# A change to a kernel

A Trainium2 kernel in raw Bass. Each change is traced through the code before it is run; then its result is given, and at the end why.

## The inputs

The reference program's inputs, by name, type and shape:

~~~text
x: float32 [12500, 256]
src: int32 [200000]
dst: int32 [200000]
L0_gnn_W: float32 [256, 512]
L0_gnn_b: float32 [256]
L0_ffn_router_w: float32 [8, 256]
L0_ffn_w1: float32 [8, 256, 256]
L0_ffn_b1: float32 [8, 256]
L0_ffn_w2: float32 [8, 256, 256]
L0_ffn_b2: float32 [8, 256]
~~~

## The kernel

This version passes the check below. Parts that the changes do not touch are left out, as marked.

~~~python
import concourse.bass as bass
from concourse import mybir
from concourse.alu_op_type import AluOpType as ALU
from contextlib import ExitStack
P = 128
N = 12500
D = 256
E = 8
EDGES = 200000
T = (N + P - 1) // P
TAIL = N - (T - 1) * P
NP = T * P
CH = 125
NCH = EDGES // CH
GC = 32
NG = NCH // GC
# ... lines 17 to 21 left out
ND = NG // 2
LAG = 2
IB = ND - LAG
# ... lines 25 to 27 left out
TP = H1 * H2
assert TP >= T
KEY = 16384
B = 7
NB = T // B
G = E * (E - 1) // 2
# ... lines 34 to 37 left out
ROW = D + 4
PADID = NP - 1
# ... lines 40 to 59 stand in the diff
    def start(self, base):
        self.base, self.n = base, 0
    def done(self, instruction):
        instruction.then_inc(self.sem, 1)
# ... lines 64 to 77 stand in the diff
    with ctx:
        def sb(name, shape, dt):
            return ctx.enter_context(nc.sbuf_tensor(name, shape, dt))
        def sem(name):
            return ctx.enter_context(nc.semaphore(name))
        big = sb("big", [P, T * D * 4], u8)
        w1s = [[sb(f"w1s{w}{c}", [P, E, D], f16) for c in range(2)] for w in range(2)]
        w2s = [[sb(f"w2s{w}{c}", [P, E, D], f16) for c in range(2)] for w in range(2)]
# ... lines 86 to 92 stand in the diff
        mv = sb("mv", [P, T, 2], f32)
        rstd = sb("rstd", [P, T], f32)
        nmr = sb("nmr", [P, T], f32)
# ... lines 96 to 102 left out
        std = sb("std", [P, T], f32)
# ... lines 104 to 108 left out
        idents = sb("idents", [P, P], f32)
# ... lines 110 to 129 left out
            def take(self, shape, dt):
                n = SIZE[dt]
                for s in shape[1:]:
                    n *= s
                a = self.base[0:shape[0], self.at:self.at + n].bitcast(dt)
                self.at += (n + 31) // 32 * 32
                assert self.at <= self.size, self.at
                names = "abcdef"[:len(shape) - 1]
                if len(names) > 1:
                    a = a.rearrange(f"p ({' '.join(names)}) -> p {' '.join(names)}",
                                    **{k: s for k, s in zip(names, shape[1:])})
                return a
        xs = Arena(big, T * D * 4).take([P, T, D], f32)
        one = Arena(arena, arena_bytes)
# ... lines 144 to 147 left out
        prep.at = one.at
# ... lines 149 to 156 left out
        weigh = one.take([CH, GC, H1, 2], bf16)
        iota = one.take([P, P, 2], bf16)
# ... lines 159 to 171 stand in the diff
        two = Arena(arena, arena_bytes)
        t32 = Arena(arena, arena_bytes).take([P, 2, B, D], f32)
        er = two.take([P, 2, B, 2 * CH], i32)
        found = two.take([P, B, CH], f32)
# ... lines 176 to 187 stand in the diff
        av, bv, uu, vv, ww = (three.take([P, RG], f32) for _ in range(5))
        pidp = three.take([P, T], bf16)
        hot = three.take([P, PAIRS, G, 2], bf16)
        e2v, dv, rv, is1, is2, w2v, w1a, w2a, w1b, w2b = (three.take([P, T], f32) for _ in range(10))
        placed = three.take([P, PAIRS, G, 2], f32)
        counts = three.take([G, T], f32)
        upto = three.take([G, T], f32)
# ... lines 195 to 218 left out
        xtl = four.take([P, 4, 2 * P], f16)
        h32 = four.take([P, 2, 4 * P], f32)
# ... lines 221 to 227 stand in the diff
        s_late = [sem(f"s_late{i}") for i in range((T - KEPT) // LATE)]
# ... lines 229 to 233 left out
        std_ready, ln_ready, var_ready = sem("std_ready"), sem("ln_ready"), sem("var_ready")
# ... lines 235 to 241 stand in the diff
        cid_ready, scaled = sem("cid_ready"), sem("scaled")
        quot_ready, hi1_ready, linear_high = sem("quot_ready"), sem("hi1_ready"), sem("linear_high")
        er_full = [sem("er_full0"), sem("er_full1")]
        er_used, gat_ready = sem("er_used"), sem("gat_ready")
        consts3_ready = sem("consts3_ready")
# ... lines 247 to 254 stand in the diff
        hot_ready, counts_ready, nt_ready, start_ready = (sem("hot_ready"), sem("counts_ready"), sem("nt_ready"),
# ... lines 256 to 311 left out
        def _(sp):
            def load_x(c):
                sp.dma_start(xs[:, c * x_chunk:(c + 1) * x_chunk, :], tokens(x, c * x_chunk, x_chunk)).then_inc(s_x[c], 16)
            def load_late(c):
                first = KEPT + c * LATE
                n = min(LATE, T - 1 - first)
                sp.dma_start(xs[:, first:first + n, :], tokens(x, first, n)).then_inc(s_late[c], 16)
                if first + n == T - 1:
# ... lines 320 to 334 stand in the diff
            for n in range(3):
                sp.dma_start(brow[n:n + 1, :], bpart[:, n, :]).then_inc(s_brows, 16)
            for c in range(2, len(s_x)):
                load_x(c)
            def load_weight(w, e, k):
                sp.dma_start(wst[:, k, :].rearrange("p (c f) -> p c f", c=2),
                             w[ds(e, 1), :, :].rearrange("e (c k) f -> k (e c) f", k=P)).then_inc(s_wst[k], 16)
# ... lines 342 to 348 stand in the diff
                load_weight(w, e, k)
            sp.wait_ge(keys_ready, 1)
            for q in range(4):
                sp.dma_start(key_part(key_rows, q), keys[q]).then_inc(s_keys, 16)
            sp.wait_ge(wgs_ready, 1)
# ... lines 354 to 374 left out
            sp.dma_start(b2t.rearrange("p e d -> p (e d)"),
                         b2.rearrange("(a e) d -> a (e d)", a=1).broadcast_to([P, E * D])).then_inc(s_b2, 16)
            for n, (first, more) in enumerate(PIECES):
                sp.wait_ge(t_ready, first + more)
                sp.dma_start(tok_rows[first * P:(first + more) * P, 0:D].rearrange("(s p) d -> p s d", p=P),
                             t32[:, n % 2, 0:more, :]).then_inc(rows_stored[n % 2], 16)
            sp.wait_ge(meta_ready, 1)
            sp.dma_start(tok_rows[:, D:ROW].rearrange("(t p) m -> p t m", p=P), meta[:, :, :]).then_inc(meta_stored, 16)
            for k in range(DEPTH):
                sp.wait_ge(out_stored[k], 16 * len(range(k, NT, DEPTH)))
        @block.gpsimd
        def _(pool):
            did = Count(pool, pool_done)
# ... lines 388 to 393 stand in the diff
            gp.memset(onesh, 1.0).then_inc(consts_ready, 1)
            did.done(gp.iota(pow2[:, :].bitcast(f32), [[4, NG]], POW0, 0, allow_small_or_imprecise_dtypes=True))
            gp.memset(eps[:, :], EPS).then_inc(iota_ready, 1)
            gp.iota(nid[:, :], [[P, T]], 0, 1, allow_small_or_imprecise_dtypes=True).then_inc(consts_ready, 1)
# ... lines 398 to 402 left out
            gp.tensor_scalar(pow2[:, :], pow2[:, :].bitcast(f32), float(1 << 23), None, ALU.mult).then_inc(consts_ready, 1)
# ... lines 404 to 472 left out
        def _(act):
            sc = nc.scalar
            def take_groups(d):
                act.wait_ge(onehots_used, 2 * d + 2)
                sums = bank[4][:, 0:2 * TP].bitcast(u16).rearrange("p (g t h) -> p g t h", g=2, h=2)
                for h in range(2):
                    g = 2 * d + h
                    last = sc.activation(vbuf[:, ds(g, 1), :].rearrange("p a t -> p (a t)"), sums[:, h, 0:T, 1], ACT.Copy,
                                         scale=pow2[:, ds(g, 1)].bitcast(f32))
# ... lines 482 to 484 left out
            adid = Count(act, act_done)
# ... lines 486 to 500 left out
            def root(k):
                sc.activation(stdb[:, k, :], sqb[:, k, :], ACT.Sqrt, bias=eps[:, :], scale=1.0 / D).then_inc(std_ready, 1)
            def deviation(p, k):
# ... lines 504 to 510 stand in the diff
                    t = 2 * i + h
                    sc.activation(xn[:, k, h, :], xs[:, ds(t, 1), :].rearrange("p a d -> p (a d)"), ACT.Identity,
                                  bias=nmr[:, ds(t, 1)], scale=rstd[:, ds(t, 1)]).then_inc(xn_ready, 1)
            def take_high(i, k, first):
                act.wait_ge(xt_ready, i + 1)
                if not first:
                    act.wait_ge(g_ready, i - 1)
                sc.activation(xh[:, k, :], bank[k][:, :], ACT.Copy).then_inc(xh_ready, 1)
            def take_low(i, k, first):
                act.wait_ge(rest_ready, i + 1)
                if not first:
                    act.wait_ge(g_ready, i - 1)
                sc.activation(xl[:, k, :], bank[7][:, :], ACT.Copy).then_inc(xl_ready, 1)
            def take_products(i, k, first):
# ... lines 525 to 531 stand in the diff
                    last = sc.activation(ws[0][c][:, ds(e, 1), :].rearrange("p e f -> p (e f)"),
                                         wst[:, k, c * D:(c + 1) * D], ACT.Copy, scale=SCALE)
                last.then_inc(w_high, 1)
            def act_pair(d, k, groups=True, ws=None, e=None):
# ... lines 536 to 556 left out
                if ahead:
                    adid.done(squares(d + 2, k))
                    adid.settle()
# ... lines 560 to 566 stand in the diff
                if ws is not None:
# ... lines 568 to 575 stand in the diff
            means(0)
            adid.done(sums(1, 1))
# ... lines 578 to 581 left out
            adid.settle()
            root(0)
# ... lines 584 to 592 stand in the diff
            for c in range(1, 2 * PA // x_chunk + 1):
# ... lines 594 to 601 left out
            for m in range(E, 2 * E):
# ... lines 603 to 615 stand in the diff
                    flat = b2t.rearrange("p e d -> p (e d)")
                    sc.activation(flat, flat, ACT.Copy, scale=SCALE).then_inc(b2_scaled, 1)
# ... lines 618 to 623 left out
                for s in range(more):
# ... lines 625 to 639 stand in the diff
                    act.wait_ge(on_used, k - 1)
                sc.activation(onval[:, k % 2, 0, :, :, :].rearrange("p t j q -> p (t j q)"),
                              onhi[:, k % 2, :, :, :].rearrange("p t j q -> p (t j q)"), ACT.Copy,
                              scale=pone[:, :]).then_inc(onval_ready, 1)
            act.wait_ge(tab_ready, 1)
            act.wait_ge(b2_scaled, 1)
            def high_tokens(i, u):
                wait_tile(act, xd_ready, i, u, 1)
                wait_tile(act, h_ready, i, u, -3)
                sc.activation(xth[:, u % 4, :], bank[u % 2][:, 0:2 * P], ACT.Copy).then_inc(xth_ready, 1)
# ... lines 650 to 653 left out
            def gelu(i, u, e):
                wait_tile(act, h_ready, i, u, 1)
                wait_tile(act, hl_ready, i, u, -1)
                for x in range(2):
                    for f in range(2):
                        at = (2 * x + f) * P
# ... lines 660 to 662 left out
            def first_bias(i, u, e):
                if not isinstance(i, int) or i > 0:
                    act.wait_ge(out_stored[u], 16 * i)
                sc.activation(ob[:, u, :], b2t[:, ds(e[0], 1), :].rearrange("p a d -> p (a d)"), ACT.Identity,
                              bias=xg[:, u, D + 1:D + 2], scale=xg[:, u, D + 2:D + 3]).then_inc(bias_ready, 1)
# ... lines 668 to 677 left out
        @block.tensor
# ... lines 679 to 684 stand in the diff
                    pe.wait_ge(scaled, d)
                for h in range(2):
                    for c in range(GC):
                        at = (h * GC + c) // 2
# ... lines 689 to 722 stand in the diff
                                  ident[:, :], start=True, stop=True)
                last.then_inc(xt_ready, 1)
            def node_rest(i, k, first=False):
# ... lines 726 to 732 left out
                mm(bank[7][:, :], nidenth[:, :], xh[:, k, :], start=False, stop=True).then_inc(rest_ready, 1)
            def pe_pair(d, k, groups=True):
                known = isinstance(d, int)
                i = d - LAG
                if groups:
                    groups_of_chunks(d)
# ... lines 739 to 749 stand in the diff
                for k in range(2):
                    pe_pair(2 * j + k, k)
            pe_pair(ND - 1, (ND - 1) % 2)
# ... lines 753 to 798 stand in the diff
                first, more = ROUTED[n]
                for t in range(first, first + more):
# ... lines 801 to 857 left out
            def tile_hidden(i, u, parts):
                wait_tile(pe, xtl_ready, i, u, 1)
                wait_tile(pe, gelu_ready, i, u, -1)
                for x in range(2):
                    for f in range(2):
                        at = (2 * x + f) * P
# ... lines 864 to 870 left out
            def tile_out(i, u, parts):
                wait_tile(pe, hl_ready, i, u, 1)
                wait_tile(pe, o_ready, i, u, -1)
                for x in range(2):
                    to = bank[4 + u % 2][:, x * D:(x + 1) * D]
                    n = 0
                    for c in range(2):
                        for a, w in ((hh, 0), (hl, 0), (hh, 1)):
                            at = (2 * x + c) * P
# ... lines 880 to 891 left out
        def _(dve):
            ve = nc.vector
            did = Count(dve, vec_done)
            def step(instruction):
                did.done(instruction)
                did.settle()
            dve.wait_ge(s_src, 16)
            step(ve.tensor_scalar(part, srcs, 7, None, ALU.logical_shift_right))
            ve.tensor_scalar(quot, part, 1.0 / H2, -0.48, ALU.mult, ALU.add).then_inc(quot_ready, 1)
            did.done(ve.scalar_tensor_tensor(lo7, part, -float(P), srcs, ALU.mult, ALU.add))
# ... lines 902 to 913 stand in the diff
                                        wgs[:, 0, :, :].rearrange("p a b -> p (a b)"), ALU.mult, ALU.subtract
# ... lines 915 to 933 left out
            def early_mean(p, k):
                of = ds(2 * p, 2)
                ve.tensor_tensor(nmr[:, of], negm[:, k, :], rstd[:, of], ALU.mult).then_inc(ln_ready, 1)
            def layer_norm(p, k):
                of = ds(2 * p, 2)
# ... lines 939 to 944 left out
            def low_onehots(d, h):
                of = slice(h * GC // 2, (h + 1) * GC // 2)
# ... lines 947 to 957 left out
            def high_products():
                for a in range(H1):
# ... lines 960 to 970 stand in the diff
                ve.tensor_tensor(xl[:, k, :], bank[k][:, :], xh[:, k, :], ALU.subtract).then_inc(xl_ready, 1)
# ... lines 972 to 978 left out
            def edge_step(d, k, base):
                known = isinstance(d, int)
                more = not known or d < ND - 1
# ... lines 982 to 1032 left out
            def node_step(d):
# ... lines 1034 to 1036 left out
                if d + 1 < T // 2:
                    statistics(d + 1, (d + 1) % 2)
                    did.settle()
# ... lines 1040 to 1047 stand in the diff
                if d < T // 2:
                    if d < PA:
# ... lines 1050 to 1054 left out
            dve.wait_ge(scaled, ND)
# ... lines 1056 to 1063 left out
            step(ve.tensor_scalar(field, latest, 8.0 * 293.0, EXP0 * 293.0, ALU.mult, ALU.subtract))
            step(ve.tensor_scalar(field, field, 11, None, ALU.logical_shift_right))
# ... lines 1066 to 1072 stand in the diff
                of = slice(b * B, (b + 1) * B)
                dve.wait_ge(er_full[b % 2], 16 * B * (b // 2 + 1))
# ... lines 1075 to 1087 left out
                ve.tensor_tensor(gat[:, of], wmi, wabs, ALU.add).then_inc(gat_ready, 1)
                for d in steps_left[2 * b + 3:2 * b + 4]:
# ... lines 1090 to 1103 stand in the diff
                step(ve.tensor_reduce(q1[:, of], oh, AX.X, ALU.max))
                step(ve.tensor_tensor(oh, rk, wide(q1), ALU.is_equal))
                step(ve.scalar_tensor_tensor(lg, oh, -1e30, lg, ALU.mult, ALU.add))
                step(ve.tensor_reduce(m2[:, of], lg, AX.X, ALU.max))
                step(ve.tensor_tensor(oh, lg, wide(m2), ALU.is_equal))
                step(ve.tensor_tensor(oh, oh, rk, ALU.mult))
                step(ve.tensor_reduce(q2[:, of], oh, AX.X, ALU.max))
                ve.tensor_tensor(a, q1[:, of], q2[:, of], ALU.max)
                did.done(ve.tensor_tensor(b, q1[:, of], q2[:, of], ALU.min))
                did.settle()
                ve.tensor_scalar(u, a, float(E - 1), None, ALU.add)
                ve.tensor_scalar(v, a, -1.0, float(E), ALU.mult, ALU.add)
                did.done(ve.tensor_tensor(w, a, b, ALU.subtract))
                did.settle()
                step(ve.tensor_tensor(u, u, v, ALU.mult))
                step(ve.scalar_tensor_tensor(pidp[:, of], u, 0.5, w, ALU.mult, ALU.add))
# ... lines 1120 to 1145 stand in the diff
                step(last)
                for s in range(more):
# ... lines 1148 to 1165 stand in the diff
            ve.memset(base, 0.0)
# ... lines 1167 to 1173 stand in the diff
            dve.wait_ge(lexp_ready, 1)
            step(ve.tensor_scalar(dv, e2v, 1.0, SCALE, ALU.add, ALU.mult))
# ... lines 1176 to 1209 left out
            for n, first in enumerate(range(0, PAIRS, BLK)):
                of = slice(first, min(first + BLK, PAIRS))
# ... lines 1212 to 1291 left out
def kernel(x, src, dst, L0_gnn_W, L0_gnn_b, L0_ffn_router_w, L0_ffn_w1, L0_ffn_b1, L0_ffn_w2, L0_ffn_b2):
# ... lines 1293 to 1298 left out
    arrays = {
        "x": np.asarray(x),
# ... lines 1301 to 1307 stand in the diff
        "w2": np.asarray(L0_ffn_w2),
# ... lines 1309 to 1316 left out
~~~

## The check

Each version is built for the chip and then run in the instruction-level simulator with its race detector on. The run must end, and the outputs must be finite and agree with the reference within bounds. A version can fail by a data race, a semaphore race, a deadlock, NaN or inf, wrong values, a read of memory that it has not written, or a refusal by the build. The simulator fills memory that was never written with NaN and refuses most reads of bytes that still belong to an earlier tile.

## Change 1, to the kernel above

~~~diff
--- before.py
+++ after.py
@@ -40,20 +40,17 @@
 DEPTH = 8
 BLK = 9
 PAIRS = T // 2
-LBANK = [2, 3, 6, 7]
-TBANK = [0, 1, 4, 5]
+XC = 3 * E
+AROW = D + E
 PBANK = [4, 5, 0, 1, 6, 7]
 RG = 28
 ROUTED = [(n, min(RG, T - n)) for n in range(0, T, RG)]
 PIECES = [(n, B) for n in range(0, T - B, B)] + [(91, 4), (95, 3)]
-TURNED = [(n, t, min(2, first + more - t)) for n, (first, more) in enumerate(PIECES) for t in range(first, first + more, 2)]
 OB = 7
 SCALE = 64.0
 EPS = 1e-5
 def gathered(n):
     return 16 * sum(PIECES[k][1] for k in range(n % 2, n + 1, 2))
-def turned(t):
-    return sum(at < t for _, at, _ in TURNED)
 class Count:
     def __init__(self, eng, sem):
         self.eng, self.sem, self.base, self.n = eng, sem, 0, 0
@@ -64,14 +61,14 @@
         self.n += 1
     def settle(self):
         self.eng.wait_ge(self.sem, self.base + self.n)
-def gnn_moe(nc, x, src_cols, edge_rows, wg, bg, rw, w1, b1, w2, b2, out):
+def gnn_moe(nc, x, src_cols, edge_rows, wg, wn, bg, bcol, rw, w1, b1, w2, b2, out):
     f32, f16, bf16, i32, u16, u8 = (mybir.dt.float32, mybir.dt.float16, mybir.dt.bfloat16, mybir.dt.int32, mybir.dt.uint16,
                                mybir.dt.uint8)
     ACT = mybir.ActivationFunctionType
     AX = mybir.AxisListType
     ds = bass.ds
     SIZE = {f32: 4, i32: 4, f16: 2, bf16: 2, u16: 2}
-    agg_rows = nc.dram_tensor("agg_rows", [NP + P, D], f32).ap()
+    agg_rows = nc.dram_tensor("agg_rows", [NP + P, AROW], f32).ap()
     tok_rows = nc.dram_tensor("tok_rows", [NP, ROW], f32).ap()
     key_rows = nc.dram_tensor("key_rows", [NCH, 2 * CH], i32).ap()
     ctx = ExitStack()
@@ -86,7 +83,12 @@
         wgs = sb("wgs", [P, 2, 2, 2 * D], f16)
         rws = sb("rws", [P, 2, E], f32)
         b1s = sb("b1s", [P, E, 2], f32)
-        bgs = sb("bgs", [P, D], f32)
+        bgs = sb("bgs", [P, AROW], f32)
+        bcols = sb("bcols", [P, 2], f32)
+        one32 = sb("one32", [P, 1], f32)
+        wxf = sb("wxf", [P, 2, XC], f32)
+        wxs = sb("wxs", [P, 2, 2, XC], f16)
+        rowk = sb("rowk", [P, 2, E], f32)
         ident = sb("ident", [P, P], f32)
         identh = sb("identh", [P, P], f16)
         nidenth = sb("nidenth", [P, P], f16)
@@ -159,13 +161,15 @@
         xn = one.take([P, 2, 2, D], f32)
         xh = one.take([P, 2, 2 * D], f16)
         xl = one.take([P, 2, 2 * D], f16)
-        pb = one.take([P, 2, 2 * D], f32)
+        pb = one.take([P, 2, 2, AROW], f32)
         wst = one.take([P, 2, 2 * D], f32)
         wgf = wst.rearrange("p k d -> p (k d)")
         onesh = one.take([P, P], f16)
         brow = one.take([P, D], f16)
         bpart = xn[0:1, 0, :, :].rearrange("p a d -> p (a d)").bitcast(f16)[:, 0:3 * D].rearrange("p (n d) -> p n d", d=D)
-        brest = pb[0:1, 0, 0:D]
+        brest = pb[0:1, 0, 0, 0:D]
+        lx = one.take([P, T, 2 * E], f32)
+        wnf = w1s[0][0].rearrange("p e d -> p (e d)").bitcast(f32).rearrange("p (a b) -> p a b", a=2)
         late = Arena(big, T * D * 4)
         late.at = KEPT * D * 4
         vbuf = late.take([P, NG, T], f32)
@@ -176,12 +180,11 @@
         wm = two.take([P, B], f32)
         wmi = two.take([P, B], i32)
         wabs = two.take([P, B], f32)
-        pg = two.take([P, 2, B, D], f32)
-        tTh = two.take([P, 4, 2 * D], f16)
-        tTl = two.take([P, 4, 2 * D], f16)
-        rwx = two.take([P, 2, E], f32)
-        rwh = two.take([P, 2, 2, E], f16)
+        pg = two.take([P, 2, B, AROW], f32)
+        two.at = (34688 + 31) // 32 * 32 if two.at < 34688 else two.at
         b2t = two.take([P, E, D], f32)
+        us = two.take([P, T, E], f32)
+        assert two.at <= 60000
         three = Arena(big, T * D * 4)
         lgc, ohc = (three.take([P, RG, E], f32) for _ in range(2))
         mx, q1, q2, m2 = (three.take([P, T], f32) for _ in range(4))
@@ -221,7 +224,13 @@
         hh = four.take([P, 4, 4 * P], f16)
         hl = four.take([P, 4, 4 * P], f16)
         ob = four.take([P, DEPTH, D], f32)
-        bank = [ctx.enter_context(nc.psum_tensor(f"bank{i}", [P, 512], f32)) for i in range(8)]
+        def psum(name, banks):
+            return ctx.enter_context(nc.psum_tensor(name, [P, banks * 512], f32))
+        bank01, lin0, bank4, lin1, bank7 = psum("bank01", 2), psum("lin0", 2), psum("bank4", 1), psum("lin1", 2), psum("bank7", 1)
+        linear = [lin0[:, :].rearrange("p (h d) -> p h d", h=2), lin1[:, :].rearrange("p (h d) -> p h d", h=2)]
+        bank = [b[:, n * 512:(n + 1) * 512] for b, banks in ((bank01, 2), (lin0, 2), (bank4, 1), (lin1, 2), (bank7, 1))
+                for n in range(banks)]
+        extra = bank01[:, :].rearrange("p (k n) -> p k n", k=2)[:, :, 0:2 * XC].rearrange("p k (h n) -> p k h n", h=2)
         s_src, s_small, s_wg = sem("s_src"), sem("s_small"), sem("s_wg")
         wgs_ready, s_edges, keys_ready, s_keys = sem("wgs_ready"), sem("s_edges"), sem("keys_ready"), sem("s_keys")
         s_x = [sem(f"s_x{i}") for i in range(KEPT // (2 * B))]
@@ -235,7 +244,7 @@
         onehots_ready, onehots_used = sem("onehots_ready"), sem("onehots_used")
         xn_ready, xt_ready, xh_ready, xl_ready = sem("xn_ready"), sem("xt_ready"), sem("xh_ready"), sem("xl_ready")
         rest_ready, w_high = sem("rest_ready"), sem("w_high")
-        g_ready, self_added, agg_copied = sem("g_ready"), sem("self_added"), sem("agg_copied")
+        g_ready, agg_copied = sem("g_ready"), sem("agg_copied")
         brow_zeroed, bparts_ready, s_brows = sem("brow_zeroed"), sem("bparts_ready"), sem("s_brows")
         agg_stored = [sem("agg_stored0"), sem("agg_stored1")]
         s_brow = sem("s_brow")
@@ -247,8 +256,8 @@
         s_b2, b2_scaled = sem("s_b2"), sem("b2_scaled")
         pg_full = [sem("pg_full0"), sem("pg_full1")]
         pg_used = sem("pg_used")
-        t_ready, tt_ready, ttc_ready, lg_ready = sem("t_ready"), sem("tt_ready"), sem("ttc_ready"), sem("lg_ready")
-        ttl_ready, rw_ready = sem("ttl_ready"), sem("rw_ready")
+        t_ready = sem("t_ready")
+        s_wn, row_padded, composed, wx_high = sem("s_wn"), sem("row_padded"), sem("composed"), sem("wx_high")
         rows_stored = [sem("rows_stored0"), sem("rows_stored1")]
         m2_ready, lexp_ready = sem("m2_ready"), sem("lexp_ready")
         meta_ready, meta_stored = sem("meta_ready"), sem("meta_stored")
@@ -320,15 +329,18 @@
                     sp.dma_start(xs[0:TAIL, T - 1, :], x[(T - 1) * P:N, :]).then_inc(s_late[c], 16)
             sp.dma_start(src_rows, src_cols).then_inc(s_src, 16)
             sp.wait_ge(s_src, 16)
-            sp.dma_start(bgs[:, :], bg.rearrange("(a d) -> a d", a=1).broadcast_to([P, D])).then_inc(s_small, 16)
+            sp.dma_start(bgs[:, 0:D], bg.rearrange("(a d) -> a d", a=1).broadcast_to([P, D])).then_inc(s_small, 16)
             load_x(0)
             sp.dma_start(wgf, wg).then_inc(s_wg, 16)
             sp.dma_start(rws[:, :, :].rearrange("p a e -> p (a e)"), rw).then_inc(s_small, 16)
             sp.dma_start(b1s[:, :, :].rearrange("p a e -> p (a e)"), b1).then_inc(s_small, 16)
+            sp.dma_start(bcols[:, :], bcol).then_inc(s_small, 16)
+            sp.dma_start(wnf.rearrange("p a b -> p (a b)"), wn).then_inc(s_wn, 16)
             for q in range(4):
                 sp.dma_start(keys[q], key_part(edge_rows, q)).then_inc(s_edges, 16)
             load_x(1)
-            sp.wait_ge(s_small, 48)
+            sp.wait_ge(s_small, 64)
+            sp.wait_ge(row_padded, 1)
             sp.dma_start(agg_rows[NP:NP + P, :], bgs[:, :]).then_inc(s_brow, 16)
             sp.wait_ge(brow_zeroed, 1)
             sp.wait_ge(bparts_ready, 1)
@@ -342,7 +354,7 @@
             def store_agg(i, k):
                 sp.wait_ge(agg_copied, i + 1)
                 sp.dma_start(agg_rows[ds(2 * i * P, 2 * P), :].rearrange("(k p) d -> p k d", p=P),
-                             pb[:, k, :].rearrange("p (k d) -> p k d", k=2)).then_inc(agg_stored[k], 16)
+                             pb[:, k, :, :]).then_inc(agg_stored[k], 16)
             def store_and_load(i, k, w, e):
                 store_agg(i, k)
                 sp.wait_ge(w_prep, i - IB)
@@ -388,6 +400,8 @@
             gp = nc.gpsimd
             gp.iota(iota, [[1, P], [0, 2]], 0, 0, allow_small_or_imprecise_dtypes=True).then_inc(iota_ready, 1)
             gp.memset(brow, 0.0).then_inc(brow_zeroed, 1)
+            gp.memset(bgs[:, D:AROW], 0.0).then_inc(row_padded, 1)
+            gp.memset(one32[:, :], 1.0).then_inc(row_padded, 1)
             for j in range(GC):
                 gp.memset(weigh.rearrange("p (g c) h q -> p g c h q", g=2)[:, :, j // 2, :, j % 2],
                           2.0 ** (BITS * j + EXP0 - 127)).then_inc(iota_ready, 1)
@@ -504,7 +518,7 @@
                 act.wait_ge(var_ready, p - PA + 1)
                 sc.activation(stdb[:, k, :], mvb[:, k, :, 1], ACT.Sqrt, bias=eps[:, :]).then_inc(std_ready, 1)
             def take_self(i, k):
-                sc.activation(xs[:, ds(2 * i, 2), :].rearrange("p a d -> p (a d)"), bank[2 + k][:, :], ACT.Copy,
+                sc.activation(xs[:, ds(2 * i, 2), :], linear[k][:, :, 0:D], ACT.Copy,
                               scale=1.0 / SCALE).then_inc(self_taken, 1)
             def normalise(i, k):
                 for h in range(2):
@@ -525,7 +539,10 @@
                 act.wait_ge(g_ready, i + 1)
                 if not first:
                     act.wait_ge(agg_stored[k], 8 * (i - k))
-                sc.activation(pb[:, k, :], bank[5 + k][:, :], ACT.Copy, scale=1.0 / SCALE).then_inc(agg_copied, 1)
+                sc.activation(pb[:, k, :, 0:D], linear[k][:, :, D:2 * D], ACT.Copy, scale=1.0 / SCALE)
+                sc.activation(pb[:, k, :, D:AROW], extra[:, k, :, 2 * E:3 * E], ACT.Copy, scale=1.0 / SCALE)
+                sc.activation(lx[:, ds(2 * i, 2), :], extra[:, k, :, 0:2 * E], ACT.Copy, scale=1.0 / SCALE
+                              ).then_inc(agg_copied, 1)
             def high_weight(m, k, ws, e):
                 act.wait_ge(s_wst[k], 8 * (m - k) + 16)
                 for c in range(2):
@@ -560,7 +577,7 @@
                     root(k)
                 if not known or i >= 0:
                     take_products(i, k, known and i < 2)
-                if groups and (not known or i >= 0):
+                if not known or i >= 0:
                     take_self(i, k)
                 if groups and (not known or i + 1 >= 0):
                     take_low(i + 1, 1 - k, known and i + 1 < 2)
@@ -568,8 +585,8 @@
                     high_weight(d - ND, 1 - k, ws, e)
             act.wait_ge(quot_ready, 1)
             sc.activation(hi1, quot, ACT.Copy).then_inc(hi1_ready, 1)
-            act.wait_ge(s_small, 48)
-            sc.activation(bpart[:, 0, :], bgs[0:1, :], ACT.Copy, scale=SCALE).then_inc(linear_high, 1)
+            act.wait_ge(s_small, 64)
+            sc.activation(bpart[:, 0, :], bgs[0:1, 0:D], ACT.Copy, scale=SCALE).then_inc(linear_high, 1)
             act.wait_ge(s_x[0], 16)
             adid.done(sums(0, 0))
             adid.settle()
@@ -584,9 +601,17 @@
             adid.done(squares(1, 1))
             adid.settle()
             root(1)
-            before_pairs = adid.n
             act.wait_ge(s_wg, 16)
             sc.activation(wgs[:, 0, :, :].rearrange("p a b -> p (a b)"), wgf, ACT.Copy, scale=SCALE).then_inc(linear_high, 1)
+            act.wait_ge(composed, 1)
+            parts = bank[7][:, 0:4 * E].rearrange("p (s c e) -> p s c e", s=2, c=2)
+            sc.activation(wxf[:, :, 0:E], parts[:, 0, :, :], ACT.Copy, scale=SCALE)
+            sc.activation(wxf[:, :, 2 * E:3 * E], parts[:, 1, :, :], ACT.Copy, scale=SCALE)
+            sc.activation(rowk[:, :, :].rearrange("p a e -> p (a e)"), bank[7][:, 4 * E:6 * E], ACT.Copy)
+            adid.done(sc.activation(wxf[:, :, E:2 * E], rws[:, :, :], ACT.Copy, scale=SCALE))
+            before_pairs = adid.n
+            adid.settle()
+            sc.activation(wxs[:, 0, :, :], wxf[:, :, :], ACT.Copy).then_inc(wx_high, 1)
             act.wait_ge(s_brows, 48)
             for d in range(4):
                 act_pair(d, d % 2)
@@ -603,13 +628,6 @@
                 act_pair(ND + m, (ND + m) % 2, groups=False, ws=w2s, e=m - E)
             for d in range(ND + 2 * E, T // 2 + LAG):
                 act_pair(d, d % 2, groups=False)
-            def copy_transposed(m):
-                _, t, n = TURNED[m]
-                act.wait_ge(tt_ready, t + n)
-                if m >= 4:
-                    act.wait_ge(lg_ready, m - 3)
-                sc.activation(tTh[:, m % 4, 0:n * D], bank[TBANK[m % 4]][:, 0:n * D], ACT.Copy).then_inc(ttc_ready, 1)
-            m = 0
             for n, (first, more) in enumerate(PIECES):
                 if n == 2:
                     act.wait_ge(s_b2, 16)
@@ -625,15 +643,8 @@
                     t = first + s
                     sc.activation(t32[:, n % 2, s, :], xs[:, t, :], ACT.Identity, bias=nmr[:, t:t + 1],
                                   scale=rstd[:, t:t + 1]).then_inc(t_ready, 1)
-                    if n >= 1 and s == 1:
-                        copy_transposed(m)
-                        m += 1
-                while m + 1 < len(TURNED) and TURNED[m + 1][0] == n:
-                    copy_transposed(m)
-                    m += 1
-            copy_transposed(m)
             act.wait_ge(m2_ready, 1)
-            sc.activation(e2v, m2, ACT.Exp, scale=1.0 / SCALE).then_inc(lexp_ready, 1)
+            sc.activation(e2v, m2, ACT.Exp).then_inc(lexp_ready, 1)
             for k in range(PAIRS // OB):
                 act.wait_ge(onhi_ready, k + 1)
                 if k >= 2:
@@ -679,6 +690,20 @@
         def _(pe):
             mm = nc.tensor.matmul
             pe.wait_ge(consts_ready, 7)
+            def compose():
+                pe.wait_ge(s_small, 64)
+                pe.wait_ge(s_wn, 16)
+                pe.wait_ge(row_padded, 2)
+                for q in range(4):
+                    for o in range(2):
+                        mm(bank[7][:, q * E:(q + 1) * E], wnf[:, o, q * P:(q + 1) * P], rws[:, o, :],
+                           start=(o == 0), stop=(o == 1))
+                for o in range(2):
+                    mm(bank[7][:, 4 * E:5 * E], one32[:, :].broadcast_to([P, P]), rws[:, o, :], start=(o == 0), stop=(o == 1))
+                for o in range(2):
+                    last = mm(bank[7][:, 5 * E:6 * E], bcols[:, o:o + 1].broadcast_to([P, P]), rws[:, o, :],
+                              start=(o == 0), stop=(o == 1))
+                last.then_inc(composed, 1)
             def groups_of_chunks(d):
                 pe.wait_ge(onehots_ready, d + 1)
                 if not isinstance(d, int) or d > 0:
@@ -689,34 +714,33 @@
                         last = mm(bank[4][:, h * TP:(h + 1) * TP], oh_lo[:, at, :, c % 2], oh_hi[:, at, :, c % 2],
                                   start=(c == 0), stop=(c == GC - 1))
                     last.then_inc(onehots_used, 1)
-            def node_linear(i, k, first, early):
+            def node_linear(i, k, first):
                 pe.wait_ge(xl_ready, i + 1)
                 if not first:
-                    if early:
-                        pe.wait_ge(self_taken, i - 1)
-                    elif i >= IB + 2:
-                        pe.wait_ge(self_added, i - IB - 1)
-                    else:
-                        pe.wait_ge(self_taken, i - 1)
+                    pe.wait_ge(self_taken, i - 1)
                     pe.wait_ge(agg_copied, i - 1)
                 for h in range(2):
-                    mm(bank[5 + k][:, h * D:(h + 1) * D], onesh, brow, start=True, stop=False)
-                    if early:
-                        mm(bank[2 + k][:, h * D:(h + 1) * D], idents[:, :],
-                           xs[:, ds(2 * i + h, 1), :].rearrange("p a d -> p (a d)"), start=True, stop=False)
+                    to = linear[k][:, h, :]
+                    mm(to[:, 0:D], idents[:, :], xs[:, ds(2 * i + h, 1), :].rearrange("p a d -> p (a d)"),
+                       start=True, stop=False)
+                    mm(to[:, D:2 * D], onesh, brow, start=False, stop=False)
                     n = 0
                     for c in range(2):
                         for a, w in ((xh, 0), (xh, 1), (xl, 0)):
-                            for to, half in ((bank[2 + k], 0), (bank[5 + k], 1)):
-                                last = mm(to[:, h * D:(h + 1) * D], a[:, k, h * D + c * P:h * D + (c + 1) * P],
-                                          wgs[:, w, c, half * D:(half + 1) * D],
-                                          start=(not early and half == 0 and n == 0), stop=(n == 5))
+                            mm(to, a[:, k, h * D + c * P:h * D + (c + 1) * P], wgs[:, w, c, :], start=False, stop=(n == 5))
+                            n += 1
+                    n = 0
+                    for c in range(2):
+                        for a, w in ((xh, 0), (xh, 1), (xl, 0)):
+                            last = mm(extra[:, k, h, :], a[:, k, h * D + c * P:h * D + (c + 1) * P], wxs[:, w, c, :],
+                                      start=(n == 0), stop=(n == 5))
                             n += 1
                 last.then_inc(g_ready, 1)
             def node_transposes(i, k, first):
                 pe.wait_ge(xn_ready, 2 * i + 2)
                 if not first:
                     pe.wait_ge(xl_ready, i - 1)
+                    pe.wait_ge(agg_copied, i - 1)
                 for h in range(2):
                     for c in range(2):
                         last = mm(bank[k][:, h * D + c * P:h * D + (c + 1) * P], xn[:, k, h, c * P:(c + 1) * P],
@@ -739,11 +763,13 @@
                 if not known or 0 <= i + 1 < T // 2:
                     node_transposes(i + 1, 1 - k, known and i + 1 < 2)
                 if not known or i >= 0:
-                    node_linear(i, k, known and i < 2, groups)
+                    node_linear(i, k, known and i < 2)
                 if groups and (not known or i + 1 >= 0):
                     node_rest(i + 1, 1 - k, known and i + 1 < 1)
+            compose()
             pe_pair(0, 0)
             pe.wait_ge(s_brows, 48)
+            pe.wait_ge(wx_high, 1)
             for d in range(1, 4):
                 pe_pair(d, d % 2)
             with pe.Fori(2, ND // 2) as j:
@@ -753,46 +779,6 @@
             for d in range(ND, T // 2 + LAG):
                 pe_pair(d, d % 2, groups=False)
             pe.wait_ge(consts3_ready, 10)
-            pe.wait_ge(rw_ready, 1)
-            def turn(m):
-                n, first, more = TURNED[m]
-                if m >= 4:
-                    pe.wait_ge(ttl_ready, m - 3)
-                for h in range(more):
-                    t = first + h
-                    pe.wait_ge(t_ready, t + 1)
-                    for c in range(2):
-                        last = nc.tensor.transpose(bank[TBANK[m % 4]][:, h * D + c * P:h * D + (c + 1) * P],
-                                                   t32[:, n % 2, t - PIECES[n][0], c * P:(c + 1) * P], ident[:, :])
-                    last.then_inc(tt_ready, 1)
-            def logit(m):
-                n, first, more = TURNED[m]
-                pe.wait_ge(ttl_ready, m + 1)
-                for h in range(more):
-                    t = first + h
-                    to = bank[LBANK[t // RG]][:, t % RG * E:(t % RG + 1) * E]
-                    k = 0
-                    for c in range(2):
-                        for a, w in ((tTh, 0), (tTh, 1), (tTl, 0)):
-                            last = mm(to, a[:, m % 4, h * D + c * P:h * D + (c + 1) * P], rwh[:, w, c, :],
-                                      start=(k == 0), stop=(k == 5))
-                            k += 1
-                last.then_inc(lg_ready, 1)
-            early = turned(3 * RG)
-            for m in range(4):
-                turn(m)
-            for m in range(4, early):
-                logit(m - 4)
-                turn(m)
-            for m in range(early - 4, early):
-                logit(m)
-            for m in range(early, early + 4):
-                turn(m)
-            for m in range(early + 4, len(TURNED)):
-                logit(m - 4)
-                turn(m)
-            for m in range(len(TURNED) - 4, len(TURNED)):
-                logit(m)
             blocks = [(n, min(n + BLK, PAIRS)) for n in range(0, PAIRS, BLK)]
             def count(n):
                 pe.wait_ge(hot_ready, n + 1)
@@ -902,12 +888,14 @@
             dve.wait_ge(quot_ready, 1)
             did.done(ve.scalar_tensor_tensor(hi2, quot, -float(H2), part, ALU.mult, ALU.add))
             def linear_weights():
-                dve.wait_ge(s_small, 48)
+                dve.wait_ge(s_small, 64)
                 dve.wait_ge(linear_high, 1)
-                did.done(ve.scalar_tensor_tensor(bpart[:, 1, :], bgs[0:1, :], SCALE, bpart[:, 0, :], ALU.mult, ALU.subtract))
-                did.done(ve.scalar_tensor_tensor(brest, bgs[0:1, :], SCALE, bpart[:, 0, :], ALU.mult, ALU.subtract))
+                did.done(ve.scalar_tensor_tensor(bpart[:, 1, :], bgs[0:1, 0:D], SCALE, bpart[:, 0, :], ALU.mult, ALU.subtract))
+                did.done(ve.scalar_tensor_tensor(brest, bgs[0:1, 0:D], SCALE, bpart[:, 0, :], ALU.mult, ALU.subtract))
                 did.settle()
                 ve.tensor_tensor(bpart[:, 2, :], brest, bpart[:, 1, :], ALU.subtract).then_inc(bparts_ready, 1)
+                dve.wait_ge(wx_high, 1)
+                ve.tensor_tensor(wxs[:, 1, :, :], wxf[:, :, :], wxs[:, 0, :, :], ALU.subtract)
                 dve.wait_ge(s_wg, 16)
                 dve.wait_ge(linear_high, 2)
                 ve.scalar_tensor_tensor(wgs[:, 1, :, :].rearrange("p a b -> p (a b)"), wgf, SCALE,
@@ -960,11 +948,6 @@
                     last = ve.tensor_tensor(oh_hi[:, :, a * H2:(a + 1) * H2, :], oh_2,
                                             oh_1[:, :, a:a + 1, :].broadcast_to([CH, GC, H2, 2]), ALU.mult)
                 last.then_inc(onehots_ready, 1)
-            def add_self(i, k):
-                dve.wait_ge(g_ready, i + 1)
-                xp = xs[:, ds(2 * i, 2), :].rearrange("p a d -> p (a d)")
-                ve.scalar_tensor_tensor(xp, bank[2 + k][:, :], 1.0 / SCALE, xp, ALU.mult, ALU.add
-                                        ).then_inc(self_added, 1)
             def low_pair(i, k):
                 dve.wait_ge(xh_ready, i + 1)
                 dve.wait_ge(g_ready, i - 1)
@@ -1040,8 +1023,6 @@
                     variance((d + 1) % 2)
                 if ND - 1 <= d - LAG < T // 2:
                     low_pair(d - LAG, d % 2)
-                if d - LAG - 1 >= IB:
-                    add_self(d - LAG - 1, (d - LAG - 1) % 2)
                 m = d - ND - 1
                 if 0 <= m < 2 * E:
                     low_weight(m, m % 2, (w1s, w2s)[m // E], m % E)
@@ -1066,7 +1047,7 @@
             step(ve.scalar_tensor_tensor(cid[:, :], group_of[:, :], float(GC), field, ALU.mult, ALU.add))
             dve.sem_inc(cid_ready, 1)
             ve.memset(xs[:, T - 1, :], 0.0).then_inc(zeroed, 1)
-            steps_left = list(range(ND, T // 2 + LAG + 1))
+            steps_left = list(range(ND, T // 2 + LAG))
             for d in steps_left[:2]:
                 node_step(d)
             for b in range(NB):
@@ -1090,14 +1071,16 @@
                     node_step(d)
             def route(c):
                 first, n = ROUTED[c]
-                dve.wait_ge(lg_ready, turned(first + n))
                 of, pairs_of = slice(first, first + n), slice(first // 2, (first + n) // 2)
                 def wide(a):
                     return a[:, of].unsqueeze(2).broadcast_to([P, n, E])
                 rk = rank.unsqueeze(1).broadcast_to([P, n, E])
-                logit = bank[LBANK[c]][:, 0:n * E].rearrange("p (t e) -> p t e", e=E)
+                logit = us[:, of, :]
                 lg, oh = lgc[:, 0:n, :], ohc[:, 0:n, :]
                 a, b, u, v, w = (x[:, 0:n] for x in (av, bv, uu, vv, ww))
+                step(ve.tensor_tensor(oh, mv[:, of, 0:1].broadcast_to([P, n, E]),
+                                      rowk[:, 0, :].unsqueeze(1).broadcast_to([P, n, E]), ALU.mult))
+                step(ve.tensor_tensor(logit, logit, oh, ALU.subtract))
                 step(ve.tensor_reduce(mx[:, of], logit, AX.X, ALU.max))
                 step(ve.tensor_tensor(lg, logit, wide(mx), ALU.subtract))
                 step(ve.scalar_tensor_tensor(oh, lg, 0.0, rk, ALU.is_equal, ALU.mult))
@@ -1120,26 +1103,23 @@
                 ve.tensor_tensor(hot[:, pairs_of, :, :], iota2[:, 1:G + 1, :].unsqueeze(1).broadcast_to([P, n // 2, G, 2]),
                                  pidp[:, of].rearrange("p (t q) -> p t q", q=2).unsqueeze(2).broadcast_to([P, n // 2, G, 2]),
                                  ALU.is_equal).then_inc(hot_ready, 1)
-            def low_turned(upto):
-                while low_turned.done < upto:
-                    m = low_turned.done
-                    n = TURNED[m][2]
-                    dve.wait_ge(ttc_ready, m + 1)
-                    if m >= 4:
-                        dve.wait_ge(lg_ready, m - 3)
-                    ve.tensor_tensor(tTl[:, m % 4, 0:n * D], bank[TBANK[m % 4]][:, 0:n * D], tTh[:, m % 4, 0:n * D],
-                                     ALU.subtract).then_inc(ttl_ready, 1)
-                    low_turned.done += 1
-            low_turned.done = 0
-            flat = rws[:, :, :].rearrange("p c e -> p (c e)")
-            step(ve.tensor_scalar(rwx.rearrange("p c e -> p (c e)"), flat, SCALE, None, ALU.mult))
-            step(ve.tensor_copy(rwh[:, 0, :, :].rearrange("p c e -> p (c e)"), rwx.rearrange("p c e -> p (c e)")))
-            ve.tensor_tensor(rwh[:, 1, :, :], rwx, rwh[:, 0, :, :], ALU.subtract).then_inc(rw_ready, 1)
-            dve.wait_ge(self_added, T // 2 - IB)
+            def row_logits():
+                every = [P, T, E]
+                srw = rowk[:, 0:1, :].broadcast_to(every)
+                dve.wait_ge(agg_copied, T // 2)
+                ve.reciprocal(std[:, :], rstd[:, :])
+                step(ve.tensor_tensor(us, nmr[:, :].unsqueeze(2).broadcast_to(every), srw, ALU.mult))
+                step(ve.tensor_tensor(us, lx[:, :, E:2 * E], us, ALU.subtract))
+                step(ve.tensor_tensor(us, us, std[:, :].unsqueeze(2).broadcast_to(every), ALU.mult))
+                step(ve.tensor_tensor(us, us, lx[:, :, 0:E], ALU.add))
+                step(ve.tensor_tensor(us, us, rowk[:, 1:2, :].broadcast_to(every), ALU.add))
+            row_logits()
+            dve.wait_ge(self_taken, T // 2)
             for n, (first, more) in enumerate(PIECES):
                 of = slice(first, first + more)
                 dve.wait_ge(pg_full[n % 2], gathered(n))
-                step(ve.tensor_tensor(xs[:, of, :], xs[:, of, :], pg[:, n % 2, 0:more, :], ALU.add))
+                ve.tensor_tensor(us[:, of, :], us[:, of, :], pg[:, n % 2, 0:more, D:AROW], ALU.add)
+                step(ve.tensor_tensor(xs[:, of, :], xs[:, of, :], pg[:, n % 2, 0:more, 0:D], ALU.add))
                 dve.sem_inc(pg_used, 1)
                 for s in range(more):
                     last = ve.bn_stats(bst3[:, s, :], xs[:, first + s, :])
@@ -1148,18 +1128,13 @@
                     last = ve.bn_aggr(mv[:, first + s, :], bst3[:, s, :])
                 step(last)
                 dve.sem_inc(var_ready, 1)
-                if n >= 1:
-                    low_turned(turned(first) - 1)
                 dve.wait_ge(std_ready, T // 2 + n + 1)
                 step(ve.reciprocal(rstd[:, of], std[:, of]))
                 ve.scalar_tensor_tensor(nmr[:, of], mv[:, of, 0], -1.0, rstd[:, of], ALU.mult, ALU.mult
                                         ).then_inc(ln_ready, 1)
-                if n == 5 or n == 9:
+                if n in (4, 8, 12):
+                    dve.wait_ge(t_ready, RG * (n // 4))
                     route(n // 4 - 1)
-                if n == len(PIECES) - 3:
-                    low_turned(turned(first))
-                    route(2)
-            low_turned(len(TURNED))
             ve.tensor_scalar(meta[:, :, 0], std[:, :], 1.0, None, ALU.add)
             ve.tensor_copy(meta[:, :, 1], mv[:, :, 0])
             ve.memset(zeros, 0.0)
@@ -1167,7 +1142,9 @@
             ve.memset(codes, 0.0)
             for n in range(AHEAD):
                 ve.memset(places.rearrange("p (k s) -> p s k", s=AHEAD)[:, n, :], float(1 << 2 * EBITS * n))
+            dve.wait_ge(t_ready, T)
             route(3)
+            step(ve.tensor_tensor(m2, m2, rstd[:, :], ALU.mult))
             dve.sem_inc(m2_ready, 1)
             ve.tensor_tensor(is1, q1, q2, ALU.is_gt)
             ve.tensor_tensor(is2, q1, q2, ALU.is_lt)
@@ -1301,7 +1278,9 @@
         "src_cols": np.pad(s.T, ((0, P - CH), (0, 0))),
         "edge_rows": np.concatenate([s, d], axis=1),
         "wg": np.asarray(L0_gnn_W).reshape(D, 2, 2, P).transpose(3, 2, 1, 0).reshape(P, 4 * D),
+        "wn": np.asarray(L0_gnn_W).reshape(2, P, 2 * D).transpose(1, 0, 2).reshape(P, 4 * D),
         "bg": np.asarray(L0_gnn_b),
+        "bcol": np.asarray(L0_gnn_b).reshape(2, P).T,
         "rw": np.asarray(L0_ffn_router_w).reshape(E, 2, P).transpose(2, 1, 0).reshape(P, 2 * E),
         "w1": np.asarray(L0_ffn_w1),
         "b1": np.asarray(L0_ffn_b1).reshape(E, 2, P).transpose(2, 0, 1).reshape(P, 2 * E),
~~~

### Trace

1. Hunks in order.
   - Constants: XC=24, AROW=264. LBANK, TBANK, TURNED and `turned` go.
   - Buffers: bgs widened; bcols, one32, wxf, wxs and rowk added. pb becomes [P,2,2,264], lx is added, and wnf is a view of w1s[0][0].
   - `two`: pg widened, tTh/tTl/rwx/rwh removed, b2t moved, us added.
   - PSUM: 2+2+1+2+1 banks, with views `linear` and `extra`.
   - Semaphores: self_added, tt_ready, ttc_ready, lg_ready, ttl_ready and rw_ready go; s_wn, row_padded, composed and wx_high come.
   - SP: two new loads, s_small 64, a row_padded wait. Pool: two memsets.
   - ACT: take_self for every pair, three copies in take_products, the wxf/rowk/wxs block, no copy_transposed.
   - PE: compose, new node_linear, one more wait in node_transposes, no turn/logit.
   - DVE: wxs low part, no add_self, row_logits, a new route.
   - Host: wn and bcol.

2. PSUM map. The `bank` list gives 0,1 | 2,3 | 4 | 5,6 | 7, eight banks in all. `linear[0]` is banks 2 and 3, `linear[1]` is 5 and 6, and `linear[k][:, h, :]` is 512 fp32, exactly one bank. `extra[:, k, h, :]` is columns 24h to 24h+23 of bank k. No matmul crosses a bank.

3. Do the two halves of a linear bank lose sums? The idents matmul on columns 0:256 has `start=True`, which by the Trainium skill's PSUM page clears the written bits of the whole bank in the written quadrants. `mm(to[:, D:2 * D], onesh, brow, start=False` then finds clear bits and overwrites, and the six 512-wide matmuls add to both halves. In `extra`, h=1's start clears h=0's bits only after h=0's group has ended. The data stay, so the values hold.

4. Can `extra` in bank k hit the transposes there? node_linear(i,k) waits `xl_ready, i + 1`. xl(i) follows xh(i), and the late low_pair reads bank k itself before signalling, so the transposed data is consumed. The next writer, node_transposes(i+2,k), waits `agg_copied` at i+1, which take_products(i) raises on its last `extra` copy. ACT's read of bank k and PE's write are therefore ordered.

5. Does that wait make a cycle? In pe_pair(d), transposes(i+1) needs take_products(i-1) from act_pair(d-1), which needs linear(i-1) from pe_pair(d-1). For i=0 and 1 `first` skips the wait. At i=2, linear needs self_taken 1 and agg_copied 1, both from pair 0. The last pair, 48, needs 47 of each. The chain only goes backward.

6. Startup: DVE waits wx_high, ACT waits composed, PE runs compose before pe_pair(0). compose needs s_small 64 (four DMAs of 16), s_wn and row_padded 2. SP issues those loads after only the s_src wait, and Pool's memsets come early. bparts_ready is signalled before DVE's wx_high wait, so s_brows is not held. `consts_ready, 7` has contributors among omitted lines; the printed ones are all Pool's. No cycle shows.

7. Bank 7 is read by ACT before wx_high, and PE waits wx_high before pe_pair(1), the first node_rest. wnf spans 4096 bytes of w1s[0][0], which ACT rewrites in high_weight much later, after `composed`. wxs[:, 1] is written on DVE ahead of wgs[:, 1], so whatever signal covers wgs covers it too. `before_pairs` moved past the added `adid.done`, so that count includes it.

8. Algebra. wn is W as [p, o, 2D], so q=0,1 gives self weights composed with the router and q=2,3 gives aggregate ones, matching `parts` (s c e). Σrw and b·rw land in rowk[0] and rowk[1]. row_logits forms std*(xn·rw − nmr*Σrw), which is x·rw since nmr = −mean*rstd. Then come self, bias and the gathered column. Bias is absent from `extra` and added once; the fallback rows have 0 in D:AROW. route subtracts mean*Σrw; the missing positive rstd does not change the order of logits, and `m2` is multiplied by rstd before Exp, whose 1/SCALE was removed. Values agree.

9. PE now reads xs for late pairs too. The last tile is zeroed and then loaded, so no NaN rows enter the idents contraction. take_self writes xs after `g_ready, i + 1`, awaited in take_products just before. self_taken totals 49 = T//2, which DVE awaits before adding pg.

10. Removed blocks. add_self's last step goes, and steps_left ends at 50, whose low_pair(48) is the last needed. route had `lg_ready`, implying t_ready; three's scratch overlays early xs tiles. The new waits are t_ready 28, 56, 84 at n=4, 8, 12, and 98 for route(3). At n=4 ACT needs only pieces 0 to 3, whose ln_ready is already out, so no cycle. PE's later counting matmuls wait hot_ready, which follows DVE's agg_copied and self_taken waits, so reuse of banks 0, 1, 5 and 6 is ordered.

11. Space in `two`: er 14016, found 3520, three small 96, pg 14784, giving 32416. Floor to 34688, b2t to 42880, us to 46016, below the assert's 60000.

12. Could us overwrite live bytes of `one`? row_logits waits agg_copied 49, not agg_stored, so pb may still be feeding a store, and us must miss pb and lx. From xn's start X, pb covers X+8192 to X+12416 and lx starts at X+17280. X rests on omitted takes. oh_lo's index range needs 16384 bytes, oh_hi 128*TP, plus oh_1, oh_2, weigh and iota: about 33 KB. The per-chunk index arrays may add more. If `assert two.at <= 60000` guards lx, X is near 42.7 KB or above, and us then lies over xn, which is dead. A smaller X, between 30464 and 37824, would make it a race. The printed lines do not settle it.

13. `std` is overwritten by row_logits before any var_ready of the pieces, so ACT's later writes follow. The us add with pg precedes the stepped xs add and pg_used on DVE. arena_bytes is omitted, and lx adds 6272 bytes to it; no total can be formed.

14. No fault follows from the printed lines. The riskiest new access is `extra` sharing banks 0 and 1 with the transposes; it is closed by `pe.wait_ge(agg_copied, i - 1)`. What remains is the unseen arena offset under us, which would give a race, and the arena size. The forecast is a pass.

Verdict before the run: it passes the check (chance of passing: 70 in 100).

### Result

The version passed the check. It also gave the right result on a Trainium2 chip.

## Why change 1 passed

A near version failed with a data race:

~~~text
PsumBankConflict: PSUM bank conflict (core 0): Activation READ(bank4) and the earlier PE WRITE(bank4) both use PSUM bank 4, partitions 0-31, and nothing orders them: the earlier instruction is PE instruction #227 and engine Activation is only synchronized with PE instructions through #213.
Prior Instruction I-4267 :  PE Matmult out=[dt.float32@bank4_set+200:[[512, 128], [1, 24]]] in=[dt.float16@wxs_set+48:[[96, 128], [1, 24]], dt.float16@arena_set+23808:[[35328, 128], [1, 128]]] start_tensor_calc=False stop_tensor_calc=False tile_size=(128, 128) tile_position=(0, 0) 
[cut]
~~~

From that version to this one (the hunks that bear on the fault; 10 others are left out):

~~~diff
--- before.py
+++ after.py
@@ -43,5 +43,4 @@
 XC = 3 * E
 AROW = D + E
-XAT = 2 * TP
 PBANK = [4, 5, 0, 1, 6, 7]
 RG = 28
@@ -232,5 +231,5 @@
         bank = [b[:, n * 512:(n + 1) * 512] for b, banks in ((bank01, 2), (lin0, 2), (bank4, 1), (lin1, 2), (bank7, 1))
                 for n in range(banks)]
-        extra = bank[4][:, XAT:XAT + 4 * XC].rearrange("p (k h n) -> p k h n", k=2, h=2)
+        extra = bank01[:, :].rearrange("p (k n) -> p k n", k=2)[:, :, 0:2 * XC].rearrange("p k (h n) -> p k h n", h=2)
         s_src, s_small, s_wg = sem("s_src"), sem("s_small"), sem("s_wg")
         wgs_ready, s_edges, keys_ready, s_keys = sem("wgs_ready"), sem("s_edges"), sem("keys_ready"), sem("s_keys")
@@ -750,4 +741,5 @@
                 if not first:
                     pe.wait_ge(xl_ready, i - 1)
+                    pe.wait_ge(agg_copied, i - 1)
                 for h in range(2):
                     for c in range(2):
~~~

The easiest place to break was where PE writes `extra`. The near version put it in `bank[4][:, XAT:XAT + 4 * XC]`, behind the chunk sums that `take_groups` reads on ACT.

Its message fits: PE #227 writes `bank4_set+200` from `wxs_set+48`, the second `extra` matmul for h=0. Counting back two `extra`, six linear, one `onesh`, one `idents` and four transpose matmuls reaches #213, the last chunk-sum matmul. ACT's `onehots_used` wait covers exactly that one. The ACT read is therefore likely `take_groups`; the message does not name it. Columns are disjoint, but the rule in the message and the Trainium skill's PSUM page goes by bank and quadrant, not address.

This version places `extra` in `bank01`, banks 0 and 1, which the transposes also use. Two lines order that sharing. `pe.wait_ge(xl_ready, i + 1)` puts the `extra` write after ACT, and in late pairs DVE, have read the transposes. The added `pe.wait_ge(agg_copied, i - 1)` in `node_transposes` puts the next transposes into that bank after ACT has copied `extra`. The move without that added wait was not run.

The trace in hindsight. The forecast was right. Step 4 decided it: transposes for i+2 wait `agg_copied` at i+1, raised by the last `extra` copy of pair i. 

Step 12 rested on omitted takes. The near message now gives the offset: `arena_set+23808`, in 2-byte elements, is byte 47616, where `xh` starts. So `xn` starts at 43520 and `pb` at 51712, provided that none of the hunks left out moves a take ahead of them. `us`, 42880 to 46016, misses `pb`, and `lx` starts at 60800, past the assert's 60000. Step 13's arena size was also unseen; the pass closes it. Step 6 left part of `consts_ready` to omitted lines.

To carry over. When a new matmul output is placed in a PSUM bank that already has users, list every engine's reads and writes of that whole bank, not just its columns, and find what orders each pair of accesses by two different engines to a shared quadrant, in both directions.
